# A change to a kernel

A Trainium2 kernel in raw Bass. Each change is traced through the code before it is run; then its result is given, and at the end why.

## The inputs

From the reference program:

~~~python
kernel_name = 'mk_conv_seq_d2_conv_nchw512_r4_034d18'
~~~

The reference program's inputs, by name, type and shape:

~~~text
x: float32 [32, 128, 32, 32]
L0_conv_W_theta: float32 [64, 128]
L0_conv_b_theta: float32 [64]
L0_conv_W_phi: float32 [64, 128]
L0_conv_b_phi: float32 [64]
L0_conv_W_fuse: float32 [128, 128]
L0_conv_b_fuse: float32 [128]
L1_conv_gn_w: float32 [128]
L1_conv_gn_b: float32 [128]
L1_conv_q_w: float32 [128, 128]
L1_conv_q_b: float32 [128]
L1_conv_k_w: float32 [128, 128]
L1_conv_k_b: float32 [128]
L1_conv_v_w: float32 [128, 128]
L1_conv_v_b: float32 [128]
L1_conv_p_w: float32 [128, 128]
L1_conv_p_b: float32 [128]
~~~

## The kernel

This version passes the check below. Parts that the changes do not touch are left out, as marked.

~~~python
from contextlib import ExitStack
import concourse.bass as bass
from concourse import mybir
F32 = mybir.dt.float32
F32R = mybir.dt.float32r
F16 = mybir.dt.float16
ALU = mybir.AluOpType
ACT = mybir.ActivationFunctionType
AX = mybir.AxisListType
C = 128
D = 64
P = 128
HALF = 512
EPS = 1e-5
GROUPS = 32
SLOTS = 16
PHASE = 8
GROUP = 4
# ... lines 19 to 27 stand in the diff
STAGE = {name: n % STAGES for n, name in enumerate(UNITS[s] for s in range(SLOTS) if UNITS[s][0] in "vw")}
H_SLOT = 2
# ... lines 30 to 35 stand in the diff
                   ident_in, group_avg_in, y):
    NB, _, N = x.shape
    KB = N // P
    assert N == PHASE * P == 2 * HALF and NB >= 5
    def tile_at(g):
        i, s = divmod(g, SLOTS)
        return int(0 <= i < NB) if s < PHASE else int(1 <= i <= NB)
# ... lines 43 to 51 stand in the diff
        if name in ("tp0", "tp1", "v0", "v1"):
            return int(-1 <= i <= NB - 2)
        if name in ("v2", "v3"):
            return int(0 <= i < NB)
        return int(name is not None and 1 <= i <= NB)
    def tp_at(g):
        return int(UNITS.get(g % SLOTS) in ("tp0", "tp1") and unit_at(g))
    def direct_at(g):
        return int(UNITS[g % SLOTS][0] in "tqk" and unit_at(g))
    def values_at(g):
        return int(UNITS[g % SLOTS][0] in "vw" and unit_at(g))
    def gn1_at(g):
        return int(UNITS.get(g % SLOTS) == "gn1" and unit_at(g))
    def h_at(g):
        i, s = divmod(g, SLOTS)
        return int(s == H_SLOT and 1 <= i <= NB)
# ... lines 68 to 73 stand in the diff
        return int(group_at(g - OUT_LAG + 3) and (g - OUT_LAG) % SLOTS >= PHASE)
    def before(what, i, s):
        if isinstance(i, int):
            return sum(what(g) for g in range(-SLOTS, SLOTS * i + s))
        at2, at3 = before(what, 2, s), before(what, 3, s)
        per = at3 - at2
        off = at2 - 2 * per
        return i * per + off if off >= 0 else i * per - (-off)
    def here(what, i, s):
        return bool(what(SLOTS * (i if isinstance(i, int) else 2) + s))
    def or_none(value):
        return max(value, 0) if isinstance(value, int) else value
# ... lines 86 to 94 stand in the diff
            return ctx.enter_context(nc.sbuf_tensor(name, shape, dt))
        def ps(name, shape):
            return ctx.enter_context(nc.psum_tensor(name, shape, F32))
        def sem(name):
            return ctx.enter_context(nc.semaphore(name))
# ... lines 100 to 106 stand in the diff
        w_q = sb("w_q", [C, C])
        w_k = sb("w_k", [C, C])
        p_t = sb("p_t", [C, C])
        v_n = sb("v_n", [C, C])
        w_pv = sb("w_pv", [C, C])
        w_hl = {n: sb(f"w_{n}_hl", [C, 2, C], F32R) for n in ("tp", "f", "q", "k", "pv")}
        xs = sb("xs", [C, N])
        xr = sb("xr", [C, N])
        x1 = sb("x1", [C, N])
        x1_res = sb("x1_res", [C, N])
        y_sb = sb("y_sb", [C, N])
        x_hi, x_lo = sb("x_hi", [C, N], F32R), sb("x_lo", [C, N], F32R)
        h = sb("h", [C, N])
        h_hi, h_lo = sb("h_hi", [C, N], F32R), sb("h_lo", [C, N], F32R)
# ... lines 121 to 135 stand in the diff
        s_ps = ps("s_ps", [P, 2, N])
        t_ps = [ps(f"t_ps{n}", [P, HALF]) for n in range(2)]
        o_ps = ps("o_ps", [C, HALF])
        m_ps = ps("m_ps", [C, HALF])
        def first_units(i):
            return isinstance(i, int) and i == -1
# ... lines 142 to 144 left out
        s_wload = sem("other_weights_loaded")
        s_const = sem("constants_set")
        s_scaled = sem("weights_scaled")
        s_wpv = sem("w_pv_product")
        s_wpv_sb = sem("w_pv_copied")
        s_whi = sem("weights_hi")
# ... lines 151 to 159 stand in the diff
        s_prob = sem("prob_ready")
# ... lines 161 to 170 stand in the diff
        s_evac = sem("unit_taken_by_act")
        s_theta = sem("theta_hi_ready")
        s_direct = sem("unit_hi_lo_ready")
# ... lines 174 to 178 left out
        s_xsplit = sem("x_split")
        s_stats = sem("bn_stats_ready")
        s_mv = sem("mean_var_ready")
        s_dev, s_dev2 = sem("dev_ready"), sem("dev2_ready")
# ... lines 183 to 186 left out
        s_carrier = sem("pool_wait_carrier")
        s_h = sem("h_split")
        block = ctx.enter_context(nc.Block())
# ... lines 190 to 196 stand in the diff
            for dst, src in LOADS0:
                sp.dma_start(dst, src).then_inc(s_wload0, 16)
            for dst, src in LOADS:
                sp.dma_start(dst, src).then_inc(s_wload, 16)
            def batch(t, b):
                return t[b] if isinstance(b, int) else t[bass.ds(b, 1)].rearrange("a c n -> c (a n)")
            def transposes(i, s):
# ... lines 204 to 232 stand in the diff
                half = int(UNITS[s][-1])
                cols = slice(half * HALF, (half + 1) * HALF)
                sp.wait_ge(s_direct, before(direct_at, i, s) + 1)
                sp.dma_start(phi2[0:D, :, cols].bitcast(F32), phi2[D:C, :, cols].bitcast(F32)).then_inc(s_phi, 16)
# ... lines 237 to 242 left out
            iterations(sp, body, first=-1)
            for half in range(2):
                sp.wait_ge(s_store[half], 16 * NB)
# ... lines 246 to 251 stand in the diff
                return mm
            def transposes(i, s, half):
                if not here(turned_at, i, s - T_LAG):
# ... lines 255 to 261 stand in the diff
                    mm = pe.transpose(t_ps[half][:, b * P:(b + 1) * P],
                                      e[:, (s - T_LAG) % 4, kb * P:(kb + 1) * P], ident[:, :])
                mm.then_inc(s_tr, 1)
            def scores(i, s, half):
                if not here(tile_at, i, s):
                    return
                n = before(tile_at, i, s)
                if half == 0:
                    pe.wait_ge(s_exp, or_none(n - 1))
# ... lines 271 to 281 left out
                else:
                    mm = product(out, [(q_hi[:, qs], k_hi[:, ks]), (q_hi[:, qs], k_lo[:, ks]),
                                       (q_lo[:, qs], k_hi[:, ks])])
                if half == 1:
                    mm.then_inc(s_scores, 1)
            def values(i, s):
                quarter = (s - PV_LAG) % GROUP
                first = s - PV_LAG - quarter
                if not here(tile_at, i, first):
                    return
# ... lines 292 to 298 stand in the diff
                        pe.wait_ge(s_split, before(values_at, i, 14))
# ... lines 300 to 322 stand in the diff
                elif name == "gn2":
                    pe.wait_ge(s_dev2, before(gn1_at, i, s))
                    mm = pe.matmul(out[:, 0:1], group_avg[:, :], dev2[:, :], start=True, stop=True)
                else:
                    part = int(name[-1])
                    half = part // 2 if name[0] in "vw" else part
                    if name[0] in "tv":
                        pe.wait_ge(s_xsplit, 2 * before(x_at, i, s) - 1 + half)
                        hi, lo, w = x_hi, x_lo, w_hl["tp" if name[0] == "t" else "f"]
                    else:
                        pe.wait_ge(s_h, 2 * before(h_at, i, s) - 1 + half)
                        hi, lo, w = h_hi, h_lo, w_hl[{"k": "k", "q": "q", "w": "pv"}[name[0]]]
                    if name[0] in "vw":
                        for b in range(2):
# ... lines 337 to 339 left out
                            mm = pe.matmul(out[:, 2 * b * C:(2 * b + 1) * C], lo[:, px], w[:, 0, :],
                                           start=False, stop=True)
                    else:
                        px = slice(half * HALF, (half + 1) * HALF)
                        mm = product(out[:, :], [(w[:, 0, :], hi[:, px]), (w[:, 0, :], lo[:, px]),
                                                  (w[:, 1, :], hi[:, px])])
                mm.then_inc(s_unit, 1)
            def body(i):
                for s in range(SLOTS):
                    transposes(i, s, 0)
# ... lines 350 to 355 stand in the diff
            pe.wait_ge(s_wload, 16 * len(LOADS))
# ... lines 357 to 362 stand in the diff
        @block.scalar
        def _(act):
            act.wait_ge(s_wload0, 16 * len(LOADS0))
            nc.scalar.activation(w_tp[:, 0:D], w_tp[:, 0:D], ACT.Copy, scale=D ** -0.5).then_inc(s_scaled, 1)
            nc.scalar.activation(vec_ready[0:D, 0:1], vec[0:D, B_TP:B_TP + 1], ACT.Copy,
                                 scale=D ** -0.5).then_inc(s_scaled, 1)
            nc.scalar.activation(vec_ready[D:C, 0:1], vec[D:C, B_TP:B_TP + 1], ACT.Copy).then_inc(s_scaled, 1)
            act.wait_ge(s_scaled, 3)
            def take_hi(i, s, half):
# ... lines 372 to 391 stand in the diff
                name, src = UNITS[s], bank(i, s)
                act.wait_ge(s_unit, before(unit_at, i, s) + 1)
                if name == "gn1":
                    nc.scalar.activation(gmv[:, :], src[:, 0:2], ACT.Copy).then_inc(s_evac, 1)
                    return
                if name == "gn2":
                    nc.scalar.activation(gvar[:, :], src[:, 0:1], ACT.Identity,
                                         bias=gmv[:, 1:2]).then_inc(s_evac, 1)
                    return
                if name[0] == "t":
                    act.wait_ge(s_scores, before(tile_at, i, PHASE))
                    cols = slice(int(name[-1]) * HALF, (int(name[-1]) + 1) * HALF)
                    nc.scalar.activation(theta2[0:D, cols], src[0:D, :], ACT.Identity,
                                         bias=vec_ready[0:D, 0:1]).then_inc(s_theta, 1)
                    nc.scalar.activation(phi2[D:C, 0, cols], src[D:C, :], ACT.Identity,
# ... lines 407 to 419 stand in the diff
                    act.wait_ge(s_gn, before(h_at, i, s) + 1)
                    act.wait_ge(s_unit, before(unit_at, i, 0))
                    nc.scalar.activation(h_hi[:, :], x1[:, :], ACT.Identity, scale=gn_a[:, 0:1],
                                         bias=gn_b[:, 0:1]).then_inc(s_hhi, 1)
                if here(x_at, i, s):
                    act.wait_ge(s_xs, 16 * (before(x_at, i, s) + 1))
                    act.wait_ge(s_unit, before(unit_at, i, 4))
                    nc.scalar.activation(x_hi[:, :], xs[:, :], ACT.Copy).then_inc(s_xhi, 1)
            def exponentials(i, s):
                s = s - 1
                if not here(tile_at, i, s):
# ... lines 431 to 448 stand in the diff
            act.wait_ge(s_wload, 16 * len(LOADS))
            nc.scalar.activation(w_q[:, :], w_q[:, :], ACT.Copy, scale=C ** -0.5).then_inc(s_scaled, 1)
            nc.scalar.activation(vec_ready[:, 1:2], vec[:, B_Q:B_Q + 1], ACT.Copy,
                                 scale=C ** -0.5).then_inc(s_scaled, 1)
            act.wait_ge(s_wpv, 1)
            nc.scalar.activation(w_pv[:, :], o_ps[:, 0:C], ACT.Copy).then_inc(s_wpv_sb, 1)
# ... lines 455 to 460 stand in the diff
            def split_weights(n):
                name, w = SPLITS[n]
                nc.vector.tensor_copy(w_hl[name][:, 0, :], w[:, :]).then_inc(s_whi, 1)
                dve.wait_ge(s_whi, n + 1)
                nc.vector.tensor_tensor(w_hl[name][:, 1, :], w[:, :], w_hl[name][:, 0, :].bitcast(F32),
                                        ALU.subtract).then_inc(s_weights, 1)
            dve.wait_ge(s_scaled, 1)
# ... lines 468 to 473 stand in the diff
                    return
# ... lines 475 to 520 stand in the diff
                half = (s - OUT_LAG) // GROUP % 2
                n = before(out0_at, i, s)
                dve.wait_ge(s_out, before(group_at, i, s - OUT_LAG) + 1)
                nc.vector.bn_stats(stats[:, half, :], x1[:, half * HALF:(half + 1) * HALF]).then_inc(s_stats, 1)
# ... lines 525 to 529 left out
            def unit_lo(i, s):
# ... lines 531 to 533 left out
                name, src = UNITS[s % SLOTS], bank(i, s)
                cols = slice(int(name[-1]) * HALF, (int(name[-1]) + 1) * HALF)
                if name[0] == "t":
                    dve.wait_ge(s_theta, before(tp_at, i, s) + 1)
                    nc.vector.scalar_tensor_tensor(out=theta2[D:C, cols], in0=src[0:D, :],
# ... lines 539 to 555 stand in the diff
                    take_lo(i, s, 0)
# ... lines 557 to 598 stand in the diff
                    pool.wait_ge(s_evac, before(unit_at, i, s) + 1)
                    nc.gpsimd.tensor_tensor(dev[:, :], mean_var[:, 0:1], gmv[:, 0:1], ALU.subtract).then_inc(s_dev, 1)
                    pool.wait_ge(s_dev, n + 1)
                    nc.gpsimd.tensor_tensor(dev2[:, :], dev[:, :], dev[:, :], ALU.mult).then_inc(s_dev2, 1)
                if UNITS.get(s) == "gn2" and here(unit_at, i, s):
                    n = before(h_at, i, 0)
                    pool.wait_ge(s_evac, before(unit_at, i, s) + 1)
                    scaled(gvar_eps[:, :], gvar[:, :], EPS, 1.0, ALU.add, ALU.mult).then_inc(s_veps, 1)
# ... lines 607 to 609 left out
                    nc.gpsimd.tensor_tensor(gn_a[:, :], rstd[:, :], vec[:, GN_W:GN_W + 1], ALU.mult).then_inc(s_gna, 1)
# ... lines 611 to 613 left out
                    nc.gpsimd.tensor_tensor(gn_b[:, :], vec[:, GN_B:GN_B + 1], gn_t[:, :],
                                            ALU.subtract).then_inc(s_gn, 1)
            def inputs_lo(i, s):
                if here(h_at, i, s):
                    n = before(h_at, i, s)
                    pool.wait_ge(s_gn, n + 1)
                    scaled(h[:, :], x1[:, :], gn_a[:, 0:1], gn_b[:, 0:1], ALU.mult,
                                            ALU.add).then_inc(s_h32, 1)
                if s in H_LO_SLOTS and here(h_at, i, H_SLOT):
                    half = H_LO_SLOTS.index(s)
# ... lines 624 to 635 stand in the diff
                name = UNITS[(s - 1) % SLOTS]
                n = before(values_at, i, s - 1)
                total, part = (stage[:, STAGE[name], :, t, :] for t in range(2))
                pool.wait_ge(s_evac, before(unit_at, i, s - 1) + 1)
                nc.gpsimd.tensor_tensor(total, total, part, ALU.add).then_inc(s_sum, 1)
                pool.wait_ge(s_pv, before(group_at, i, 0) if name[0] == "w"
                             else before(group_at, i, PHASE if s > PHASE else -PHASE))
                values = (v_hi[1], v_lo[1]) if name[0] == "w" else (v_hi[0], v_lo[0])
                hi, lo = (v[:, 2 * int(name[-1]):2 * int(name[-1]) + 2, :] for v in values)
# ... lines 645 to 647 left out
                rest(lo, total, hi, s_split)
            def body(i):
                for s in range(SLOTS):
                    normalise(i, s)
# ... lines 652 to 658 stand in the diff
           L1_conv_v_b, L1_conv_p_w, L1_conv_p_b):
    import numpy as np
# ... lines 661 to 684 left out
~~~

## The check

Each version is built for the chip and then run in the instruction-level simulator with its race detector on. The run must end, and the outputs must be finite and agree with the reference within bounds. A version can fail by a data race, a semaphore race, a deadlock, NaN or inf, wrong values, a read of memory that it has not written, or a refusal by the build. The simulator fills memory that was never written with NaN and refuses most reads of bytes that still belong to an earlier tile.

## Change 1, to the kernel above

~~~diff
--- before.py
+++ after.py
@@ -19,9 +19,11 @@
 T_LAG = 3
 PV_LAG = 7
 OUT_LAG = 11
-CROSSED = 0
-CAST_LAG = 5
 E_SCALE = 32768.0
+V_TOP = 16384.0
+BOUND_MIN = 1e-20
+NORM_MAX = 64.0
+CROSSED = (0,)
 UNITS = {0: "gn1", 1: "gn2", 2: "v2", 3: "v3", 4: "k0", 5: "k1", 6: "q0", 7: "w0", 8: "q1",
          9: "tp0", 10: "w1", 11: "tp1", 12: "w2", 13: "w3", 14: "v0", 15: "v1"}
 STAGES = 4
@@ -30,6 +32,11 @@
 H_LO_SLOTS = (3, 4)
 X_SLOT = 7
 X_LO_SLOTS = (8, 10)
+XS_SLOT = 11
+XR_SLOT = 6
+RES_SLOTS = (5, 9)
+BOUND_SLOT = 1
+SCALE_SLOT = 12
 INS = ["x", "w_theta_t", "w_phi_t", "w_fuse_t", "q_w_t", "k_w_t", "p_w_t", "v_w", "vectors", "ident", "group_avg"]
 B_TP, B_FUSE, B_Q, B_K, B_V, B_P, GN_W, GN_B = range(8)
 def attention_pair(nc: bass.Bass, x, w_theta_t, w_phi_t, w_fuse_t, q_w_t, k_w_t, p_w_t, v_w, vectors,
@@ -43,9 +50,9 @@
     def group_at(g):
         return int(g % GROUP == GROUP - 1 and tile_at(g))
     def crossed_at(g):
-        return int(tile_at(g) and g % GROUP == CROSSED)
+        return int(tile_at(g) and g % GROUP in CROSSED)
     def turned_at(g):
-        return int(tile_at(g) and g % GROUP != CROSSED)
+        return int(tile_at(g) and g % GROUP not in CROSSED)
     def unit_at(g):
         i, s = divmod(g, SLOTS)
         name = UNITS.get(s)
@@ -68,6 +75,17 @@
     def x_at(g):
         i, s = divmod(g, SLOTS)
         return int(s == X_SLOT and -1 <= i <= NB - 2)
+    def xs_at(g):
+        i, s = divmod(g, SLOTS)
+        return int(s == XS_SLOT and -1 <= i <= NB - 3)
+    def bound_at(g):
+        i, s = divmod(g, SLOTS)
+        return int(s == BOUND_SLOT and -1 <= i <= NB - 2)
+    def xr_at(g):
+        i, s = divmod(g, SLOTS)
+        return int(s == XR_SLOT and 0 <= i < NB)
+    def layer1_at(g):
+        return int(g % SLOTS >= PHASE and tile_at(g))
     def out0_at(g):
         return int(group_at(g - OUT_LAG + 3) and (g - OUT_LAG) % SLOTS < PHASE)
     def out1_at(g):
@@ -86,9 +104,9 @@
     def iterations(eng, body, first):
         for i in range(first, 2):
             body(i)
-        with eng.Fori(2, NB - 1) as i:
+        with eng.Fori(2, NB - 2) as i:
             body(i)
-        for i in (NB - 1, NB, NB + 1):
+        for i in (NB - 2, NB - 1, NB, NB + 1):
             body(i)
     with ExitStack() as ctx:
         def sb(name, shape, dt=F32):
@@ -100,7 +118,7 @@
         ident = sb("ident_sb", [P, P])
         group_avg = sb("group_avg_sb", [P, P])
         vec = sb("vec", [C, 8])
-        vec_ready = sb("vec_ready", [C, 3])
+        vec_ready = sb("vec_ready", [C, 5])
         neg_half = sb("neg_half", [C, 1])
         w_tp = sb("w_tp", [C, C])
         w_f = sb("w_f", [C, C])
@@ -121,15 +139,23 @@
         stage = sb("stage", [P, STAGES, 2, 2, C])
         theta2 = sb("theta2", [C, N], F32R)
         phi2 = sb("phi2", [C, 2, N], F32R)
-        q_hi, q_lo = sb("q_hi", [C, N], F32R), sb("q_lo", [C, N], F32R)
-        k_hi, k_lo = sb("k_hi", [C, N], F32R), sb("k_lo", [C, N], F32R)
-        v_hi = [sb(f"v_hi{n}", [P, KB, C], F32R) for n in range(2)]
-        v_lo = [sb(f"v_lo{n}", [P, KB, C], F32R) for n in range(2)]
+        q_hi, q_lo = sb("q_hi", [C, N], F16), sb("q_lo", [C, N], F16)
+        k_hi, k_lo = sb("k_hi", [C, N], F16), sb("k_lo", [C, N], F16)
+        v_hi = [sb(f"v_hi{n}", [P, KB, C], F16) for n in range(2)]
+        v_lo = [sb(f"v_lo{n}", [P, KB, C], F16) for n in range(2)]
         e = sb("e", [P, 4, N])
-        et = [sb(f"et{n}", [P, 2, KB, HALF], F32R) for n in range(2)]
-        pair = sb("pair", [P, 2, N], F16)
-        pair_t = sb("pair_t", [P, 2 * KB, P], F16)
+        et = [sb(f"et{n}", [P, GROUP, 2 * KB, P], F16) for n in range(2)]
+        pair = sb("pair", [P, len(CROSSED), 2, N], F16)
+        rden_e = sb("rden_e", [P, 4])
+        neg_raw = sb("neg_raw", [P, 4])
         neg_max, den, rden = sb("neg_max", [P, 4]), sb("den", [P, 4]), sb("rden", [P, 4])
+        ones = sb("ones", [C, P])
+        w_max, h_abs, h_max = sb("w_max", [C, 4]), sb("h_abs", [C, 2]), sb("h_max", [C, 1])
+        bound_in, bound1 = sb("bound_in", [C, 5]), sb("bound1", [P, 5])
+        sum1, clamped1, scale1 = sb("sum1", [P, 3]), sb("clamped1", [P, 3]), sb("scale1", [P, 3])
+        exp_scale, out_scale = sb("exp_scale", [P, 1]), [sb(f"out_scale{n}", [P, 1]) for n in range(2)]
+        x_max, x_bound = sb("x_max", [C, 1]), sb("x_bound", [C, 1])
+        clamped0, scale0 = sb("clamped0", [P, 1]), sb("scale0", [P, 1])
         stats, mean_var, gmv = sb("stats", [C, 2, 6]), sb("mean_var", [C, 2]), sb("gmv", [C, 2])
         dev, dev2, gvar, gvar_eps, rstd = (sb(n, [C, 1]) for n in ("dev", "dev2", "gvar", "gvar_eps", "rstd"))
         gn_a, gn_t, gn_b = (sb(n, [C, 1]) for n in ("gn_a", "gn_t", "gn_b"))
@@ -151,9 +177,11 @@
         s_weights = sem("weights_split")
         s_xs = sem("xs_loaded")
         s_xr = sem("xr_loaded")
-        s_copy = [sem(f"x1_res_copied{n}") for n in range(2)]
+        s_xr_bias = sem("xr_with_bias")
+        s_copy = [sem(f"x1_res_ready{n}") for n in range(2)]
         s_store = [sem(f"y_stored{n}") for n in range(2)]
         s_scores = sem("scores_ready")
+        s_raw = sem("neg_raw_ready")
         s_max = sem("neg_max_ready")
         s_exp = sem("exp_ready")
         s_rden = sem("rden_ready")
@@ -161,10 +189,18 @@
         s_tr = sem("transposed")
         s_thi = sem("et_hi_ready")
         s_tlo = sem("et_lo_ready")
+        s_rden_e = sem("rden_e_ready")
         s_pair_hi = sem("pair_hi_ready")
         s_pair = sem("pair_ready")
-        s_pair_t = sem("pair_transposed")
-        s_cast = sem("pair_cast")
+        s_pair_t = [sem(f"pair_transposed{n}") for n in range(len(CROSSED))]
+        s_w_max, s_h_abs, s_h_max = sem("w_max_ready"), sem("h_abs_ready"), sem("h_max_ready")
+        s_b_abs, s_bound_in = sem("biases_abs_ready"), sem("layer1_bound_terms")
+        s_bound1_ps, s_bound1 = sem("layer1_bound_product"), sem("layer1_bound_copied")
+        s_sum1, s_clamped1, s_scale1 = sem("layer1_bound_sum"), sem("layer1_bound_clamped"), sem("layer1_scales")
+        s_const1, s_w_scaled = sem("layer1_constants"), sem("layer1_weights_scaled")
+        s_xmax, s_xbound = sem("x_max_ready"), sem("x_bound_term")
+        s_bound0_ps, s_clamped0, s_scale0 = sem("layer0_bound_product"), sem("layer0_bound"), sem("layer0_scale")
+        s_oscale0 = sem("layer0_out_scale")
         s_pv = sem("value_product_ready")
         s_out = sem("output_taken")
         s_unit = sem("unit_ready")
@@ -190,7 +226,7 @@
         LOADS0 = ((w_tp[:, 0:D], w_theta_t), (w_tp[:, D:C], w_phi_t), (vec[:, :], vectors), (w_f[:, :], w_fuse_t))
         LOADS = ((ident[:, :], ident_in), (p_t[:, :], p_w_t), (v_n[:, :], v_w), (w_q[:, :], q_w_t),
                  (w_k[:, :], k_w_t), (group_avg[:, :], group_avg_in))
-        SPLITS = (("tp", w_tp), ("f", w_f), ("q", w_q), ("k", w_k), ("pv", w_pv))
+        SPLITS = (("tp", w_tp), ("f", w_f), ("pv", w_pv), ("q", w_q), ("k", w_k))
         @block.sync
         def _(sp):
             sp.dma_start(xs[:, :], x[0]).then_inc(s_xs, 16)
@@ -204,29 +240,27 @@
                 t = s - T_LAG
                 if not here(crossed_at, i, t):
                     return
-                n = before(crossed_at, i, t)
-                sp.wait_ge(s_pair, n + 1)
+                r = CROSSED.index(t % GROUP)
+                sp.wait_ge(s_pair, before(crossed_at, i, t) + 1)
                 sp.sem_inc(s_carrier)
-                sp.wait_ge(s_cast, n)
+                sp.wait_ge(s_pv, or_none(before(group_at, i, t - t % GROUP) - 1))
                 sp.sem_inc(s_carrier)
-                sp.dma_start_transpose(pair_t[:, :, :], pair[:, :, :].rearrange("q a n -> q (a n)")).then_inc(s_pair_t, 16)
+                sp.dma_start_transpose(et[t // GROUP % 2][:, t % GROUP, :, :],
+                                       pair[:, r, :, :].rearrange("q a n -> q (a n)")).then_inc(s_pair_t[r], 16)
             def image_loads(i, s):
                 if s == 0 and here(out0_at, i, OUT_LAG):
                     sp.wait_ge(s_out, before(group_at, i, -PHASE))
                     sp.dma_start(xr[:, :], batch(x, i)).then_inc(s_xr, 16)
-                if s == 1 and here(x_at, i, X_SLOT) and not first_units(i):
-                    sp.wait_ge(s_xsplit, 2 * before(x_at, i, 0))
-                    sp.dma_start(xs[:, :], batch(x, i + 1)).then_inc(s_xs, 16)
+                if here(xs_at, i, s):
+                    sp.wait_ge(s_xsplit, 2 * before(x_at, i, s))
+                    sp.dma_start(xs[:, :], batch(x, i + 2)).then_inc(s_xs, 16)
             def outputs(i, s):
-                if s not in (OUT_LAG - PHASE, OUT_LAG - PHASE + GROUP):
+                if s not in (OUT_LAG - PHASE, OUT_LAG - PHASE + GROUP) or not here(out1_at, i, s):
                     return
                 half = s // GROUP
                 cols = slice(half * HALF, (half + 1) * HALF)
                 sp.wait_ge(s_out, before(group_at, i, s + 1 - OUT_LAG + 3))
-                if here(out1_at, i, s):
-                    sp.dma_start(batch(y, i - 2)[:, cols], y_sb[:, cols]).then_inc(s_store[half], 16)
-                if here(h_at, i, H_SLOT):
-                    sp.dma_start(x1_res[:, cols], x1[:, cols]).then_inc(s_copy[half], 16)
+                sp.dma_start(batch(y, i - 2)[:, cols], y_sb[:, cols]).then_inc(s_store[half], 16)
             def phi_copies(i, s):
                 if UNITS[s][0] != "t" or not here(tp_at, i, s):
                     return
@@ -246,6 +280,7 @@
         @block.tensor
         def _(pe):
             pe.wait_ge(s_weights, 2)
+            pe.wait_ge(s_const, 2)
             def product(out, terms, start=True, stop=True):
                 for n, (lhs_t, rhs) in enumerate(terms):
                     mm = pe.matmul(out, lhs_t, rhs, start=start and n == 0, stop=stop and n == len(terms) - 1)
@@ -255,7 +290,7 @@
                     return
                 n = before(turned_at, i, s - T_LAG)
                 if half == 0:
-                    pe.wait_ge(s_prob, before(tile_at, i, s - T_LAG) + 1)
+                    pe.wait_ge(s_prob, n + 1)
                 pe.wait_ge(s_tlo, or_none(2 * n - 1 + half))
                 for b in range(GROUP):
                     kb = GROUP * half + b
@@ -292,7 +327,8 @@
                 layer = int(first % SLOTS >= PHASE)
                 if quarter == 0:
                     pe.wait_ge(s_tlo, 2 * before(turned_at, i, first + GROUP))
-                    pe.wait_ge(s_cast, before(crossed_at, i, first + GROUP))
+                    for r in range(len(CROSSED)):
+                        pe.wait_ge(s_pair_t[r], 16 * before(group_at, i, first) + 16)
                     if s == PV_LAG:
                         pe.wait_ge(s_split, before(values_at, i, 4))
                     if s == PV_LAG + PHASE:
@@ -300,23 +336,34 @@
                     pe.wait_ge(s_out, before(group_at, i, first))
                 g = first // GROUP % 2
                 for kb in (2 * quarter, 2 * quarter + 1):
-                    mm = product(o_ps[:, :], [(v_hi[layer][:, kb, :], et[g][:, 0, kb, :]),
-                                              (v_lo[layer][:, kb, :], et[g][:, 0, kb, :]),
-                                              (v_hi[layer][:, kb, :], et[g][:, 1, kb, :])],
+                    mm = product(o_ps[:, :], [(v_hi[layer][:, kb, :], et[g][:, :, kb, :]),
+                                              (v_lo[layer][:, kb, :], et[g][:, :, kb, :]),
+                                              (v_hi[layer][:, kb, :], et[g][:, :, KB + kb, :])],
                                  start=kb == 0, stop=kb == KB - 1)
                 if quarter == 3:
                     mm.then_inc(s_pv, 1)
+            def bound(i, s):
+                if not here(bound_at, i, s):
+                    return
+                pe.wait_ge(s_evac, before(unit_at, i, s))
+                pe.wait_ge(s_direct, before(direct_at, i, s))
+                pe.wait_ge(s_xbound, before(bound_at, i, s) + 1)
+                if here(unit_at, i, s):
+                    pe.wait_ge(s_dev2, before(gn1_at, i, s))
+                pe.matmul(m_ps[:, 1:2], ones[:, :], x_bound[:, :], start=True, stop=True).then_inc(s_bound0_ps, 1)
             def unit(i, s):
                 if not here(unit_at, i, s):
                     return
                 name = UNITS[s]
                 out = bank(i, s)
                 if first_units(i):
+                    pe.wait_ge(s_clamped0, before(bound_at, i, s))
                     pe.wait_ge(s_evac, or_none(before(unit_at, i, s) - 1))
                     pe.wait_ge(s_direct, or_none(before(unit_at, i, s) - 1))
                 else:
                     pe.wait_ge(s_evac, before(unit_at, i, s))
                     pe.wait_ge(s_direct, before(direct_at, i, s))
+                    pe.wait_ge(s_clamped0, before(bound_at, i, s))
                 if name == "gn1":
                     pe.wait_ge(s_mv, before(gn1_at, i, s) + 1)
                     mm = pe.matmul(out[:, 0:2], group_avg[:, :], mean_var[:, :], start=True, stop=True)
@@ -350,6 +397,7 @@
                     transposes(i, s, 1)
                     scores(i, s, 0)
                     scores(i, s, 1)
+                    bound(i, s)
                     unit(i, s)
                     values(i, s)
             body(-1)
@@ -357,6 +405,11 @@
             pe.wait_ge(s_evac, before(unit_at, 0, 0))
             pe.matmul(o_ps[:, 0:C], v_n[:, :], p_t[:, :], start=True, stop=True)
             pe.matmul(o_ps[:, C:C + 1], p_t[:, :], vec[:, B_V:B_V + 1], start=True, stop=True).then_inc(s_wpv, 1)
+            pe.wait_ge(s_scaled, 6)
+            pe.wait_ge(s_bound_in, 3)
+            pe.wait_ge(s_b_abs, 2)
+            pe.matmul(o_ps[:, 2 * C:2 * C + 5], ones[:, :], bound_in[:, :], start=True, stop=True).then_inc(s_bound1_ps, 1)
+            pe.wait_ge(s_bound1, 1)
             body(0)
             pe.wait_ge(s_weights, len(SPLITS))
             iterations(pe, body, first=1)
@@ -372,20 +425,21 @@
                 t = s - T_LAG
                 if not here(turned_at, i, t):
                     return
-                if half == 0 and t % GROUP == CROSSED + 1:
-                    act.wait_ge(s_pv, or_none(before(group_at, i, t) - 1))
+                if half == 0:
+                    act.wait_ge(s_pv, or_none(before(group_at, i, t - t % GROUP) - 1))
                 act.wait_ge(s_tr, 2 * before(turned_at, i, t) + 1 + half)
-                cols = slice(t % GROUP * P, (t % GROUP + 1) * P)
-                nc.scalar.activation(et[t // GROUP % 2][:, 0, GROUP * half:GROUP * (half + 1), cols],
+                nc.scalar.activation(et[t // GROUP % 2][:, t % GROUP, GROUP * half:GROUP * (half + 1), :],
                                      t_ps[half][:, :].rearrange("k (b q) -> k b q", b=GROUP),
                                      ACT.Copy).then_inc(s_thi, 1)
             def pair_hi(i, s):
-                t = s - T_LAG
+                t = s - 2
                 if not here(crossed_at, i, t):
                     return
-                act.wait_ge(s_prob, before(tile_at, i, t) + 1)
-                act.wait_ge(s_pair_t, 16 * before(crossed_at, i, t))
-                nc.scalar.activation(pair[:, 0, :], e[:, t % 4, :], ACT.Copy).then_inc(s_pair_hi, 1)
+                r = CROSSED.index(t % GROUP)
+                act.wait_ge(s_rden_e, before(crossed_at, i, t) + 1)
+                act.wait_ge(s_pair_t[r], 16 * before(group_at, i, t - t % GROUP))
+                nc.scalar.activation(pair[:, r, 0, :], e[:, t % 4, :], ACT.Identity,
+                                     scale=rden_e[:, t % 4:t % 4 + 1]).then_inc(s_pair_hi, 1)
             def take_unit(i, s):
                 if not here(unit_at, i, s):
                     return
@@ -407,13 +461,15 @@
                                          bias=vec_ready[D:C, 0:1]).then_inc(s_evac, 1)
                 elif name[0] in "vw":
                     act.wait_ge(s_split, or_none(before(values_at, i, s) + 1 - STAGES))
+                    if name[0] == "v":
+                        act.wait_ge(s_scale0, before(bound_at, i, 0 if s < SCALE_SLOT else s))
                     nc.scalar.activation(stage[:, STAGE[name], :, :, :],
-                                         src[:, :].rearrange("p (b t c) -> p b t c", b=2, t=2),
-                                         ACT.Copy).then_inc(s_evac, 1)
+                                         src[:, :].rearrange("p (b t c) -> p b t c", b=2, t=2), ACT.Identity,
+                                         scale=scale0[:, 0:1] if name[0] == "v" else scale1[:, 2:3]).then_inc(s_evac, 1)
                 else:
                     act.wait_ge(s_scores, before(tile_at, i, 0))
                     cols = slice(int(name[-1]) * HALF, (int(name[-1]) + 1) * HALF)
-                    hi, bias = (q_hi, vec_ready[:, 1:2]) if name[0] == "q" else (k_hi, vec[:, B_K:B_K + 1])
+                    hi, bias = (q_hi, vec_ready[:, 3:4]) if name[0] == "q" else (k_hi, vec_ready[:, 4:5])
                     nc.scalar.activation(hi[:, cols], src[:, :], ACT.Identity, bias=bias).then_inc(s_evac, 1)
             def inputs_hi(i, s):
                 if here(h_at, i, s):
@@ -431,18 +487,20 @@
                     return
                 n = before(tile_at, i, s)
                 act.wait_ge(s_max, n + 1)
-                if s % GROUP == CROSSED:
-                    act.wait_ge(s_pair, before(crossed_at, i, s))
+                if s % GROUP in CROSSED:
+                    act.wait_ge(s_pair, before(crossed_at, i, s - GROUP + 1))
                 else:
                     act.wait_ge(s_tr, 2 * before(turned_at, i, s - GROUP + 1))
-                nc.scalar.activation(e[:, s % 4, :], s_ps[:, s % 2, :], ACT.Exp, bias=neg_max[:, s % 4:s % 4 + 1],
+                scale = exp_scale[:, 0:1] if s % SLOTS >= PHASE else 1.0
+                nc.scalar.activation(e[:, s % 4, :], s_ps[:, s % 2, :], ACT.Exp, scale=scale,
+                                     bias=neg_max[:, s % 4:s % 4 + 1],
                                      accum_out=den[:, s % 4:s % 4 + 1]).then_inc(s_exp, 1)
             def body(i):
                 for s in range(SLOTS):
                     take_hi(i, s, 0)
                     take_hi(i, s, 1)
+                    exponentials(i, s)
                     pair_hi(i, s)
-                    exponentials(i, s)
                     take_unit(i, s)
                     inputs_hi(i, s)
             body(-1)
@@ -455,6 +513,8 @@
             nc.scalar.activation(vec_ready[:, 2:3], o_ps[:, C:C + 1], ACT.Identity,
                                  bias=vec[:, B_P:B_P + 1]).then_inc(s_scaled, 1)
             act.wait_ge(s_scaled, 6)
+            act.wait_ge(s_const1, 2)
+            act.wait_ge(s_w_scaled, 4)
             iterations(act, body, first=0)
         @block.vector
         def _(dve):
@@ -468,6 +528,17 @@
             split_weights(0)
             dve.wait_ge(s_wload0, 16 * len(LOADS0))
             split_weights(1)
+            def largest(to, of):
+                nc.vector.tensor_reduce(to, of, AX.X, ALU.max, apply_absolute_value=True).then_inc(s_w_max, 1)
+            def absolute(to, of, sem):
+                nc.vector.scalar_tensor_tensor(out=to, in0=of, scalar=-1.0, in1=of, op0=ALU.mult,
+                                               op1=ALU.max).then_inc(sem, 1)
+            largest(w_max[:, 3:4], w_f[:, :])
+            absolute(h_abs[:, :], vec[:, GN_W:GN_B + 1], s_h_abs)
+            dve.wait_ge(s_h_abs, 1)
+            nc.vector.scalar_tensor_tensor(out=h_max[:, :], in0=h_abs[:, 0:1], scalar=NORM_MAX, in1=h_abs[:, 1:2],
+                                           op0=ALU.mult, op1=ALU.add).then_inc(s_h_max, 1)
+            dve.wait_ge(s_h_max, 1)
             dve.wait_ge(s_scaled, 3)
             def reciprocal(i, s):
                 if not here(tile_at, i, s - 2):
@@ -475,46 +546,60 @@
                 dve.wait_ge(s_exp, before(tile_at, i, s - 2) + 1)
                 c = (s - 2) % 4
                 nc.vector.reciprocal(rden[:, c:c + 1], den[:, c:c + 1]).then_inc(s_rden, 1)
+                if here(crossed_at, i, s - 2):
+                    dve.wait_ge(s_rden, before(tile_at, i, s - 2) + 1)
+                    nc.vector.tensor_scalar(rden_e[:, c:c + 1], rden[:, c:c + 1], E_SCALE, None,
+                                            ALU.mult).then_inc(s_rden_e, 1)
             def take_lo(i, s, half):
                 t = s - T_LAG
                 if half == 0 and here(crossed_at, i, t):
+                    r = CROSSED.index(t % GROUP)
                     dve.wait_ge(s_pair_hi, before(crossed_at, i, t) + 1)
-                    nc.vector.tensor_tensor(pair[:, 1, :], e[:, t % 4, :], pair[:, 0, :],
-                                            ALU.subtract).then_inc(s_pair, 1)
+                    nc.vector.scalar_tensor_tensor(out=pair[:, r, 1, :], in0=e[:, t % 4, :],
+                                                   scalar=rden_e[:, t % 4:t % 4 + 1], in1=pair[:, r, 0, :],
+                                                   op0=ALU.mult, op1=ALU.subtract).then_inc(s_pair, 1)
                 if not here(turned_at, i, t):
                     return
                 dve.wait_ge(s_thi, 2 * before(turned_at, i, t) + 1 + half)
-                blocks, cols = slice(GROUP * half, GROUP * (half + 1)), slice(t % GROUP * P, (t % GROUP + 1) * P)
-                g = t // GROUP % 2
-                nc.vector.tensor_tensor(et[g][:, 1, blocks, cols],
+                tile = et[t // GROUP % 2][:, t % GROUP, :, :]
+                nc.vector.tensor_tensor(tile[:, KB + GROUP * half:KB + GROUP * (half + 1), :],
                                         t_ps[half][:, :].rearrange("k (b q) -> k b q", b=GROUP),
-                                        et[g][:, 0, blocks, cols].bitcast(F32), ALU.subtract).then_inc(s_tlo, 1)
+                                        tile[:, GROUP * half:GROUP * (half + 1), :], ALU.subtract).then_inc(s_tlo, 1)
             def maxima(i, s):
                 s = s - 1
                 if not here(tile_at, i, s):
                     return
                 dve.wait_ge(s_scores, before(tile_at, i, s) + 1)
-                nc.vector.tensor_reduce(neg_max[:, s % 4:s % 4 + 1], s_ps[:, s % 2, :], AX.X, ALU.max,
-                                        negate=True).then_inc(s_max, 1)
+                c = s % 4
+                if not here(layer1_at, i, s):
+                    nc.vector.tensor_reduce(neg_max[:, c:c + 1], s_ps[:, s % 2, :], AX.X, ALU.max,
+                                            negate=True).then_inc(s_max, 1)
+                    return
+                nc.vector.tensor_reduce(neg_raw[:, c:c + 1], s_ps[:, s % 2, :], AX.X, ALU.max,
+                                        negate=True).then_inc(s_raw, 1)
+                dve.wait_ge(s_raw, before(layer1_at, i, s) + 1)
+                nc.vector.tensor_scalar(neg_max[:, c:c + 1], neg_raw[:, c:c + 1], exp_scale[:, 0:1], None,
+                                        ALU.mult).then_inc(s_max, 1)
             def outputs(i, s):
                 first = s - OUT_LAG
                 half = first // GROUP % 2
                 cols = slice(half * HALF, (half + 1) * HALF)
                 if here(out0_at, i, s):
                     dve.wait_ge(s_pv, before(group_at, i, first) + 1)
-                    dve.wait_ge(s_xr, i * 16 + 16)
+                    dve.wait_ge(s_xr_bias, before(xr_at, i, s))
+                    dve.wait_ge(s_oscale0, before(xr_at, i, s))
                     dve.wait_ge(s_h, 2 * before(h_at, i, s))
                     dve.wait_ge(s_hhi, before(h_at, i, s))
-                    dve.wait_ge(s_copy[half], 16 * before(h_at, i, s))
-                    nc.vector.scalar_tensor_tensor(out=x1[:, cols], in0=o_ps[:, :], scalar=vec[:, B_FUSE:B_FUSE + 1],
-                                                   in1=xr[:, cols], op0=ALU.add, op1=ALU.add).then_inc(s_out, 1)
+                    dve.wait_ge(s_copy[half], before(h_at, i, s))
+                    nc.vector.scalar_tensor_tensor(out=x1[:, cols], in0=o_ps[:, :], scalar=out_scale[0][:, 0:1],
+                                                   in1=xr[:, cols], op0=ALU.mult, op1=ALU.add).then_inc(s_out, 1)
                 if here(out1_at, i, s):
                     dve.wait_ge(s_pv, before(group_at, i, first) + 1)
                     n = before(lambda g: out1_at(g) and (g - OUT_LAG) // GROUP % 2 == half, i, s)
-                    dve.wait_ge(s_copy[half], 16 * (n + 1))
+                    dve.wait_ge(s_copy[half], n + 1)
                     dve.wait_ge(s_store[half], 16 * n)
-                    nc.vector.scalar_tensor_tensor(out=y_sb[:, cols], in0=o_ps[:, :], scalar=vec_ready[:, 2:3],
-                                                   in1=x1_res[:, cols], op0=ALU.add, op1=ALU.add).then_inc(s_out, 1)
+                    nc.vector.scalar_tensor_tensor(out=y_sb[:, cols], in0=o_ps[:, :], scalar=out_scale[1][:, 0:1],
+                                                   in1=x1_res[:, cols], op0=ALU.mult, op1=ALU.add).then_inc(s_out, 1)
             def statistics(i, s):
                 if not here(out0_at, i, s):
                     return
@@ -539,17 +624,45 @@
                                                    scalar=vec_ready[0:D, 0:1], in1=theta2[0:D, cols].bitcast(F32),
                                                    op0=ALU.add, op1=ALU.subtract)
                     hi, lo, bias, rows = phi2[D:C, 0, cols], phi2[D:C, 1, cols], vec_ready[D:C, 0:1], slice(D, C)
+                    hi_read = hi.bitcast(F32)
                 elif name[0] == "q":
-                    hi, lo, bias, rows = q_hi[:, cols], q_lo[:, cols], vec_ready[:, 1:2], slice(0, C)
+                    hi, lo, bias, rows = q_hi[:, cols], q_lo[:, cols], vec_ready[:, 3:4], slice(0, C)
+                    hi_read = hi
                 else:
-                    hi, lo, bias, rows = k_hi[:, cols], k_lo[:, cols], vec[:, B_K:B_K + 1], slice(0, C)
+                    hi, lo, bias, rows = k_hi[:, cols], k_lo[:, cols], vec_ready[:, 4:5], slice(0, C)
+                    hi_read = hi
                 dve.wait_ge(s_evac, before(unit_at, i, s) + 1)
-                nc.vector.scalar_tensor_tensor(out=lo, in0=src[rows, :], scalar=bias, in1=hi.bitcast(F32),
+                nc.vector.scalar_tensor_tensor(out=lo, in0=src[rows, :], scalar=bias, in1=hi_read,
                                                op0=ALU.add, op1=ALU.subtract).then_inc(s_direct, 1)
+            def values_scale(i, s):
+                n = before(bound_at, i, 0)
+                if s == 0 and here(xr_at, i, XR_SLOT):
+                    dve.wait_ge(s_clamped0, n)
+                    nc.vector.tensor_scalar(out_scale[0][:, :], clamped0[:, :], 1 / E_SCALE, None,
+                                            ALU.mult).then_inc(s_oscale0, 1)
+                if s == 0 and here(bound_at, i, BOUND_SLOT):
+                    dve.wait_ge(s_xs, 16 * (n + 1))
+                    nc.vector.tensor_reduce(x_max[:, :], xs[:, :], AX.X, ALU.max,
+                                            apply_absolute_value=True).then_inc(s_xmax, 1)
+                    dve.wait_ge(s_xmax, n + 1)
+                    dve.wait_ge(s_bound0_ps, n)
+                    nc.vector.tensor_tensor(x_bound[:, :], x_max[:, :], w_max[:, 3:4], ALU.mult).then_inc(s_xbound, 1)
+                if s == BOUND_SLOT + 1 and here(bound_at, i, BOUND_SLOT):
+                    dve.wait_ge(s_bound0_ps, n + 1)
+                    if here(unit_at, i, BOUND_SLOT):
+                        dve.wait_ge(s_unit, before(unit_at, i, BOUND_SLOT) + 1)
+                    dve.wait_ge(s_oscale0, before(xr_at, i, s if isinstance(i, int) and i < 0 else SLOTS))
+                    nc.vector.tensor_scalar(clamped0[:, :], m_ps[:, 1:2], BOUND_MIN, 1 / V_TOP, ALU.max,
+                                            ALU.mult).then_inc(s_clamped0, 1)
+                if s == SCALE_SLOT and here(bound_at, i, BOUND_SLOT):
+                    dve.wait_ge(s_clamped0, n + 1)
+                    dve.wait_ge(s_evac, before(unit_at, i, 4))
+                    nc.vector.reciprocal(scale0[:, :], clamped0[:, :]).then_inc(s_scale0, 1)
             def body(i):
                 for s in range(SLOTS):
                     reciprocal(i, s)
                     maxima(i, s)
+                    values_scale(i, s)
                     unit_lo(i, s)
                     outputs(i, s)
                     statistics(i, s)
@@ -557,42 +670,73 @@
                     aggregate(i, s)
                     take_lo(i, s, 1)
             body(-1)
-            dve.wait_ge(s_scaled, 4)
+            dve.wait_ge(s_scaled, 5)
+            dve.wait_ge(s_wload, 16 * len(LOADS))
+            largest(w_max[:, 0:1], w_q[:, :])
+            largest(w_max[:, 1:2], w_k[:, :])
+            absolute(bound_in[:, 3:4], vec_ready[:, 1:2], s_b_abs)
+            absolute(bound_in[:, 4:5], vec[:, B_K:B_K + 1], s_b_abs)
+            dve.wait_ge(s_wpv_sb, 1)
             split_weights(2)
-            dve.wait_ge(s_wload, 16 * len(LOADS))
+            largest(w_max[:, 2:3], w_pv[:, :])
+            dve.wait_ge(s_w_max, 4)
+            for n in range(3):
+                nc.vector.tensor_tensor(bound_in[:, n:n + 1], w_max[:, n:n + 1], h_max[:, :],
+                                        ALU.mult).then_inc(s_bound_in, 1)
+            dve.wait_ge(s_bound1_ps, 1)
+            nc.vector.tensor_copy(bound1[:, :], o_ps[:, 2 * C:2 * C + 5]).then_inc(s_bound1, 1)
+            dve.wait_ge(s_bound1, 1)
+            nc.vector.tensor_tensor(sum1[:, 0:2], bound1[:, 0:2], bound1[:, 3:5], ALU.add).then_inc(s_sum1, 1)
+            nc.vector.tensor_copy(sum1[:, 2:3], bound1[:, 2:3]).then_inc(s_sum1, 1)
+            dve.wait_ge(s_sum1, 2)
+            nc.vector.tensor_scalar(clamped1[:, :], sum1[:, :], BOUND_MIN, 1 / V_TOP, ALU.max,
+                                    ALU.mult).then_inc(s_clamped1, 1)
+            dve.wait_ge(s_clamped1, 1)
+            nc.vector.reciprocal(scale1[:, :], clamped1[:, :]).then_inc(s_scale1, 1)
+            nc.vector.tensor_tensor(exp_scale[:, :], clamped1[:, 0:1], clamped1[:, 1:2], ALU.mult).then_inc(s_const1, 1)
+            nc.vector.tensor_scalar(out_scale[1][:, :], clamped1[:, 2:3], 1 / E_SCALE, None,
+                                    ALU.mult).then_inc(s_const1, 1)
+            dve.wait_ge(s_scale1, 1)
+            dve.wait_ge(s_const1, 2)
+            for n, to, of in ((0, w_q[:, :], w_q[:, :]), (1, w_k[:, :], w_k[:, :]),
+                              (0, vec_ready[:, 3:4], vec_ready[:, 1:2]), (1, vec_ready[:, 4:5], vec[:, B_K:B_K + 1])):
+                nc.vector.tensor_scalar(to, of, scale1[:, n:n + 1], None, ALU.mult).then_inc(s_w_scaled, 1)
+            dve.wait_ge(s_w_scaled, 4)
             split_weights(3)
-            dve.wait_ge(s_wpv_sb, 1)
             split_weights(4)
             dve.wait_ge(s_scaled, 6)
             iterations(dve, body, first=0)
         @block.gpsimd
         def _(pool):
             nc.gpsimd.memset(neg_half[:, :], -0.5).then_inc(s_const, 1)
-            pool.wait_ge(s_const, 1)
+            nc.gpsimd.memset(ones[:, :], 1.0).then_inc(s_const, 1)
+            pool.wait_ge(s_const, 2)
             pool.wait_ge(s_wload0, 16 * len(LOADS0))
             def scaled(*args):
                 pool.sem_inc(s_carrier)
                 return nc.gpsimd.tensor_scalar(*args)
             def normalise(i, s):
-                if not here(tile_at, i, s - 2):
+                if not here(turned_at, i, s - 2):
                     return
                 pool.wait_ge(s_rden, before(tile_at, i, s - 2) + 1)
                 c = (s - 2) % 4
-                by = E_SCALE if c == CROSSED else 1.0
-                scaled(e[:, c, :], e[:, c, :], rden[:, c:c + 1], by, ALU.mult, ALU.mult).then_inc(s_prob, 1)
-            def cast(i, s):
-                t = s - CAST_LAG
-                if not here(crossed_at, i, t):
-                    return
-                pool.wait_ge(s_pair_t, 16 * before(crossed_at, i, t) + 16)
-                pool.wait_ge(s_pv, or_none(before(group_at, i, t) - 1))
-                cols = slice(t % GROUP * P, (t % GROUP + 1) * P)
-                scaled(et[t // GROUP % 2][:, :, :, cols].rearrange("k a b q -> k (a b) q"), pair_t[:, :, :],
-                       1 / E_SCALE, 1.0, ALU.mult, ALU.mult).then_inc(s_cast, 1)
+                scaled(e[:, c, :], e[:, c, :], rden[:, c:c + 1], E_SCALE, ALU.mult,
+                                        ALU.mult).then_inc(s_prob, 1)
+            def residuals(i, s):
+                if here(xr_at, i, s):
+                    n = before(xr_at, i, s)
+                    pool.wait_ge(s_xr, 16 * (n + 1))
+                    scaled(xr[:, :], xr[:, :], 1.0, vec[:, B_FUSE:B_FUSE + 1], ALU.mult, ALU.add).then_inc(s_xr_bias, 1)
+                if s in RES_SLOTS and here(h_at, i, H_SLOT):
+                    half = RES_SLOTS.index(s)
+                    cols = slice(half * HALF, (half + 1) * HALF)
+                    pool.wait_ge(s_out, before(group_at, i, OUT_LAG - PHASE + GROUP * half + 1 - OUT_LAG + 3))
+                    scaled(x1_res[:, cols], x1[:, cols], 1.0, vec_ready[:, 2:3], ALU.mult,
+                           ALU.add).then_inc(s_copy[half], 1)
             def rounded(out, in_, sem):
                 scaled(out, in_, 1.0, 1.0, ALU.mult, ALU.mult).then_inc(sem, 1)
             def rest(out, in_, hi, sem):
-                nc.gpsimd.tensor_tensor(out, in_, hi.bitcast(F32), ALU.subtract).then_inc(sem, 1)
+                nc.gpsimd.tensor_tensor(out, in_, hi, ALU.subtract).then_inc(sem, 1)
             def group_norm(i, s):
                 if UNITS.get(s) == "gn1" and here(unit_at, i, s):
                     n = before(h_at, i, 0)
@@ -624,12 +768,12 @@
                     cols = slice(half * HALF, (half + 1) * HALF)
                     pool.wait_ge(s_h32, before(h_at, i, s))
                     pool.wait_ge(s_hhi, before(h_at, i, s))
-                    rest(h_lo[:, cols], h[:, cols], h_hi[:, cols], s_h)
+                    rest(h_lo[:, cols], h[:, cols], h_hi[:, cols].bitcast(F32), s_h)
                 if s in X_LO_SLOTS and here(x_at, i, X_SLOT):
                     half = X_LO_SLOTS.index(s)
                     cols = slice(half * HALF, (half + 1) * HALF)
                     pool.wait_ge(s_xhi, before(x_at, i, s))
-                    rest(x_lo[:, cols], xs[:, cols], x_hi[:, cols], s_xsplit)
+                    rest(x_lo[:, cols], xs[:, cols], x_hi[:, cols].bitcast(F32), s_xsplit)
             def split_values(i, s):
                 if not here(values_at, i, s - 1):
                     return
@@ -652,7 +796,7 @@
                     inputs_lo(i, s)
                     split_values(i, s)
                     group_norm(i, s)
-                    cast(i, s)
+                    residuals(i, s)
             iterations(pool, body, first=-1)
 def kernel(x, L0_conv_W_theta, L0_conv_b_theta, L0_conv_W_phi, L0_conv_b_phi, L0_conv_W_fuse, L0_conv_b_fuse,
            L1_conv_gn_w, L1_conv_gn_b, L1_conv_q_w, L1_conv_q_b, L1_conv_k_w, L1_conv_k_b, L1_conv_v_w,
~~~

### Trace

1. Hunks in order.
 - Constants: CAST_LAG goes; V_TOP, BOUND_MIN, NORM_MAX and slots for xs, xr, res, bound and scale come.
 - Predicates xs_at, bound_at, xr_at, layer1_at; the symbolic loop ends at NB-2.
 - Buffers: q, k, v and et become fp16; et is [P,4,16,128]; pair_t goes; rden_e, neg_raw, ones and the bound and scale tiles come. Many new semaphores.
 - SP: the transpose writes et directly, xs loads at slot 11, and the x1_res copy leaves SP.
 - PE: bound products in m_ps[:,1:2] and o_ps[:,256:261].
 - ACT: pair_hi at lag 2, scaled exp and scaled stage.
 - DVE: rden_e, neg_raw, values_scale and a long prologue.
 - Pool: normalise only for turned tiles; residuals; no cast.

2. Does the et layout agree? The transpose of pair[:, r] (2048 columns) fills blocks 0..15, hi 0..7 and lo 8..15. PE reads `et[g][:, :, kb, :]` and `KB + kb`, 4×128 = 512 columns, matching o_ps. ACT and DVE write the same places. et takes 2×16 KiB instead of 2×32 KiB, so space falls.

3. Can the DMA overwrite et while PE reads it? For group n SP waits s_pv >= n-1, so group n-2 has finished with the same buffer. ACT now waits likewise on every half 0. PE waits `16 * before(group_at, i, first) + 16`: group 0 gives 16, group 5 gives 96, one DMA per group. The next DMA on that semaphore needs s_pair, which needs pair_hi, which waits for the old count, so two never overlap.

4. e and its statistics. s_prob now counts turned tiles, and PE waits n+1 with n from turned_at. A crossed e slot is rewritten after `s_pair, before(crossed_at, i, s - GROUP + 1)`, which includes tile s-4. That s_pair follows pair_hi, which follows s_rden_e, so e, den, rden and rden_e are all free. Could ACT block? At slot s it runs exp(s-1), then pair_hi(s-2), whose rden_e comes from DVE's slot-s reciprocal, which needs only exp(s-2). No cycle.

5. Numeric range. Crossed e is scaled to at most 32768, inside fp16. v is divided by bound/16384, the bound being the sum over channels of max|x|·max|w|. out_scale multiplies back clamped0/32768. For layer 1, group norm over 4×1024 values gives at most 64 = NORM_MAX. Scores are restored by exp_scale, the product of both clamps, in the scale and in neg_max alike. The bias columns enter the bound and are scaled with the weights.

6. xs: the load at i=-1, slot 11, waits only s_xsplit >= 2. That comes from ACT x_hi (s_unit >= 0 here) and Pool, with no DVE in the chain. DVE's new reduce reads xs at i=-1, slot 0. Is it unordered? SP meets phi_copies for tp0 first, at slot 9: `UNITS[s]` is indexed without a modulus, so it takes the plain slot, and it waits s_direct >= 1. That increment is DVE's, after its wait on s_xmax. SP's body itself is left out, but this use places slot 9 before slot 11. In middle trips, i=2 loads x[4] after s_xsplit 8; DVE at i=3 waits s_xs 16·5, and initial plus i=-1..2 makes 5 loads. The last load is at i=NB-3, index NB-1, in bounds.

7. Do symbolic counts stay linear at NB=5? before(what,3,s) needs events at i=3: bound_at and x_at reach NB-2=3. xs_at reaches only 2, yet it appears only under here(), evaluated at 2.

8. clamped0 and scale0. For i=-1, DVE slot 2 waits s_bound0_ps 1, and PE slot 1 waits s_xbound 1 and s_const 2. For i=2, out_scale[0] is made at slot 0 from the bound of i=1, which is for x[2]; the slot 2 overwrite waits s_oscale0 >= 3, reached at that slot 0. scale0 changes at slot 12 after v2 and v3 are evacuated; v0 at slot 14 waits the new count. The earlier read of out_scale[0] at slot 15 has completed by the s_out wait in statistics.

9. w_max[:,3:4] has no s_w_max wait before x_bound. Between them DVE waits s_h_abs and s_h_max, set by later DVE operations. The Trainium skill on the Vector engine calls its queue strict FIFO, and says one intervening DVE operation removes the stale read. Unchanged unit_lo likewise lets one s_direct stand for two instructions.

10. m_ps at slots 1 and 2. bound waits s_evac and s_direct, so gn1 is out. gn2 then writes column 0 after the bound product on the same engine; its start flag clears bits, and column 1 keeps its data, as the Trainium skill's PSUM page says. DVE waits s_unit past gn2 before reading column 1, so no PE write overlaps. v2 waits s_clamped0 and s_evac. What remains is ACT reading m_ps[:,0:1] for gn2 while DVE reads m_ps[:,1:2]: nothing orders those two reads. The PSUM page counts read against read in one bank and quadrant as a collision on silicon. No bytes overlap and neither writes; whether this detector reports it cannot be read from the code. It stays open as the chief risk.

11. Prologue. PE makes w_pv, ACT copies it (s_wpv_sb, s_scaled 6), DVE forms bound_in, PE multiplies after s_bound_in 3, DVE copies and sets s_bound1, PE enters body(0). Behind body(-1), DVE's s_scaled 5 needs only loads, and ACT's waits for s_const1 and s_w_scaled come after all its producers. No loop. o_ps is read by ACT before s_scaled 6 and only then written again.

12. Residuals. xr gets its bias at Pool slot 6, and DVE slot 11 waits s_xr_bias i+1. x1_res half 0 at Pool slot 5 waits for group 11's output (DVE slot 3), half 1 at slot 9 for group 15's (slot 7); DVE slot 11 waits s_copy i. At i=1 the count for half 0 is 2, from i=0. vec_ready[:,2:3] is ordered through DVE's s_scaled 6 wait before its first s_out. SP's removed copy took only its own waits along.

13. Weighing: counts, buffers and scales close. The riskiest new memory access is the xs reduce, closed by SP's s_direct wait in phi_copies; the parallel ACT and DVE reads of m_ps are the one item left open. A pass is expected, with a bank conflict as the likeliest failure.

Verdict before the run: it passes the check (chance of passing: 73 in 100).

### Result

The version failed with a data race.

~~~text
PsumBankConflict: PSUM bank conflict (core 0): DVE READ(m_ps) and the earlier Activation READ(m_ps) both use PSUM bank 7, partitions 0-31, and nothing orders them: the earlier instruction is Activation instruction #48 and engine DVE is only synchronized with Activation instructions through #47.
Prior Instruction I-2903 : ACT Activation wait:S[unit_ready]>=12 out=[dt.float32@gvar_set:[[1, 128], [1, 1]]] in=[dt.float32@m_ps_set:[[512, 128], [1, 1]], dt.float32@gmv_set+1:[[2, 128], [1, 1]], 1, 0] func=ActivationFunctionType.Identity  update:S[unit_taken_by_act]++1
Current Instruction I-4064 : DVE TensorScalarPtr wait:S[layer0_out_scale]>=2 out=[dt.float32@clamped0_set:[[1, 128], [1, 1]]] in=[dt.float32@m_ps_set+1:[[512, 128], [1, 1]], 0.00000000000000000001, 0.00006103515625] op0=AluOpType.max reverse0=False op1=AluOpType.mult reverse1=False apply_transpose=False is_tensor_scalar_addr=False is_scalar_tensor_tensor=False is_tensor_tensor_scan=False negate_second_output=False  update:S[layer0_bound]++1
~~~

## Why change 1 failed

Another version passed the same check. Against the failing version:

~~~diff
--- before.py
+++ after.py
@@ -650,7 +650,7 @@
                 if s == BOUND_SLOT + 1 and here(bound_at, i, BOUND_SLOT):
                     dve.wait_ge(s_bound0_ps, n + 1)
                     if here(unit_at, i, BOUND_SLOT):
-                        dve.wait_ge(s_unit, before(unit_at, i, BOUND_SLOT) + 1)
+                        dve.wait_ge(s_evac, before(unit_at, i, BOUND_SLOT) + 1)
                     dve.wait_ge(s_oscale0, before(xr_at, i, s if isinstance(i, int) and i < 0 else SLOTS))
                     nc.vector.tensor_scalar(clamped0[:, :], m_ps[:, 1:2], BOUND_MIN, 1 / V_TOP, ALU.max,
                                             ALU.mult).then_inc(s_clamped0, 1)
~~~

The message names ACT's gn2 read of `m_ps` column 0, `nc.scalar.activation(gvar[:, :], src[:, 0:1], ...)` (I-2903), and DVE's `clamped0` read, `m_ps[:, 1:2]` (I-4064).

Units number 4 at i=-1 and 6 at i=0. At i=1, gn1 is therefore unit 11 and gn2 unit 12. ACT starts on `unit_ready>=12`. DVE waits `dve.wait_ge(s_unit, before(unit_at, i, BOUND_SLOT) + 1)`, also 12, so PE releases both readers with one increment. DVE's last wait, `layer0_out_scale>=2`, counts DVE's own work. DVE thus knows ACT only through #47, and gn2's read is #48. `m_ps` fills the eighth bank, number 7, after four for `s_ps`, two for `t_ps` and one for `o_ps`.

The deciding rule is in the message and in the Trainium skill's PSUM page: two engines may not access one bank and quadrant at once, reads included, even at disjoint columns.

The repair waits `s_evac` to the same count, 12. gn2's own activation raises it, so ACT's read has completed and PE's write before it. This cures the fault.

A chip is exposed too. The PSUM page measured ScalarE-read with VectorE-read raising `PSUM_COLLISION`, mostly with wrong data. Whether these two one-column reads overlap in a given execution is not run.

The trace in hindsight. Step 10 found the exact pair, said "nothing orders them" and cited the page's rule. It then held that "whether this detector reports it cannot be read from the code", and step 13 forecast a pass. The check as stated fails a version for a data race, the result files this bank conflict under that heading, and the page names read against read. Setting `s_unit ... + 1` in DVE beside the same count in `take_unit` shows a certain missing order from i=1 on.

Step 9 credits "strict FIFO" to the Vector engine page; that wording stands in the tensor engine page. It also leans on "Unchanged unit_lo likewise", which is practice in passing code and no proof.

To carry over. When a change adds a PSUM read in a bank and quadrant that another engine also reads, check that one reader waits for the other's completion, on its semaphore or through an engine that has waited for it. A shared wait on the PE product orders neither reader against the other, even at different columns.
